# A change to a kernel

A Trainium2 kernel in Tile. Each change is traced through the code before it is run; then its result is given, and at the end why.

## The inputs

From the reference program:

~~~python
kernel_name = 'mk_conv_preact_d4_conv_nchw384_098fb3'
~~~

The reference program's inputs, by name, type and shape:

~~~text
x: float32 [8, 384, 32, 32]
L0_conv_in_proj_w: float32 [1536, 384]
L0_conv_conv_w: float32 [768, 3]
L0_conv_conv_b: float32 [768]
L0_conv_x_proj_w: float32 [56, 768]
L0_conv_dt_proj_w: float32 [768, 24]
L0_conv_dt_proj_b: float32 [768]
L0_conv_A_log: float32 [768, 16]
L0_conv_D: float32 [768]
L0_conv_out_proj_w: float32 [384, 768]
L1_conv_fft_filter: float32 [384, 8, 5]
L1_conv_w_in: float32 [384, 384]
L1_conv_w_dw: float32 [384, 1, 3, 3]
L1_conv_w_out: float32 [384, 192]
L2_conv_ln_w: float32 [384]
L2_conv_ln_b: float32 [384]
L2_conv_in_proj_w: float32 [1536, 384]
L2_conv_conv_w: float32 [768, 3]
L2_conv_conv_b: float32 [768]
L2_conv_x_proj_w: float32 [56, 768]
L2_conv_dt_proj_w: float32 [768, 24]
L2_conv_dt_proj_b: float32 [768]
L2_conv_A_log: float32 [768, 16]
L2_conv_D: float32 [768]
L2_conv_out_proj_w: float32 [384, 768]
L2_conv_mlp_w1: float32 [1536, 384]
L2_conv_mlp_b1: float32 [1536]
L2_conv_mlp_w2: float32 [384, 1536]
L2_conv_mlp_b2: float32 [384]
L3_conv_k: float32 [384, 1, 3, 3]
~~~

## The kernel

This version passes the check below. Parts that the changes do not touch are left out, as marked.

~~~python
from collections import deque
from contextlib import ExitStack
import numpy as np
import concourse.bass as bass
import concourse.tile as tile
from concourse import mybir
from concourse._compat import with_exitstack
F32 = mybir.dt.float32
AF = mybir.ActivationFunctionType
ALU = mybir.AluOpType
PSUM = bass.MemoryType.PSUM
DRAM = bass.MemoryType.DRAM
P = 128
B, C, H, W = 8, 384, 32, 32
L = H * W
KC = C // P
DI = 2 * C
ND = DI // P
NS = 16
R = C // 16
DT0 = 2 * NS
RX = DT0 + 1 + R
T = 512
NCH = L // T
FF = 4 * C
NF = FF // P
Q96 = C // 4
PS = 8
GS = C // 32
GN_EPS = 1e-5
LN_EPS = 1e-5
E8 = 8
NSUB = 4
# ... lines 34 to 43 stand in the diff
def _img(ap):
# ... lines 45 to 60 stand in the diff
        live["ps"] += 1
# ... lines 62 to 67 stand in the diff
            if act_set["now"] != "exp":
                nc.scalar.preload_act_table_set(SET_EXP)
                act_set["now"] = "exp"
# ... lines 71 to 76 stand in the diff
    nc.sync.dma_start(selbc, a["c_selbc"])
    sely = const.tile([P, NSUB, 32], F32, name="sely")
    nc.sync.dma_start(sely, a["c_sely"])
    selr = const.tile([P, NSUB, P], F32, name="selr")
    nc.sync.dma_start(selr, a["c_selr"])
    one_row = const.tile([RX, 1], F32, name="one_row")
    nc.sync.dma_start(one_row, a["c_one"])
    eps_gn = const.tile([P, 1], F32, name="eps_gn")
    nc.vector.memset(eps_gn, GN_EPS)
    eps_ln = const.tile([P, 1], F32, name="eps_ln")
    nc.vector.memset(eps_ln, LN_EPS)
# ... lines 88 to 115 stand in the diff
        act(nmean, ps, AF.Copy, scale=-1.0)
        ps_done()
        yield
        dv = wk.tile([P, KC, 1], F32, tag="gdv", name="gdv", bufs=2)
# ... lines 120 to 131 stand in the diff
        return rstd, nbias
    def group_norm(dst, src, k, stats):
        rstd, nbias = stats
# ... lines 135 to 141 stand in the diff
        w["in"] = wk.tile([P, KC, 2 * DI], F32, tag="w_in", name="w_in")
        for k in range(KC):
            nc.sync.dma_start(w["in"][:, k, :], a[pre + "in_proj"][k * P : (k + 1) * P, :])
        w["x"] = wk.tile([P, ND, RX], F32, tag="w_x", name="w_x")
# ... lines 146 to 165 stand in the diff
            return x
        def load_block(b, h, k):
# ... lines 168 to 216 stand in the diff
                nc.gpsimd.tensor_mul(
                    hal[:, :, 0:2], prev, vec[:, :, 0:1].to_broadcast([P, ND, 2])
# ... lines 219 to 273 stand in the diff
                .unsqueeze(0).to_broadcast([NS, E8, 2 * T]),
            )
        def times(s, i, j, engine, in_=None):
            g = s["g", i]
            engine.tensor_mul(
                g, g if in_ is None else in_,
# ... lines 280 to 286 stand in the diff
                nc.tensor.matmul(
                    dA[:, j, :], selr[rows, sub, :], s["dt"][k][rows, :], start=True, stop=True
                )
            if i % PER_K == PER_K - 1:
# ... lines 291 to 298 stand in the diff
                nc.vector.tensor_tensor_scan(
                    h[:, j, :],
                    dA[:, j, :],
                    g[:, j, :],
                    0.0 if s["c"] == 0 else carry[:, q : q + 1],
# ... lines 304 to 440 stand in the diff
        w1out = p1.tile([Q96, 2, C], F32, name="w1out")
        w1dw = p1.tile([Q96, 4, 9], F32, name="w1dw")
        dft = p1.tile([P, P], F32, name="dft")
        idft = p1.tile([P, P], F32, name="idft")
        gain = p1.tile([P, C], F32, name="gain")
        tp = p1.tile([Q96, 4, H + 2, W + 2], F32, name="tp")
        def load_layer1():
            nc.sync.dma_start(w1in, a["l1_w_in"].rearrange("(k p) o -> p k o", p=P))
            nc.sync.dma_start(w1out, a["l1_w_out"].rearrange("(k p) o -> p k o", p=Q96))
            nc.sync.dma_start(w1dw, a["l1_w_dw"].rearrange("(k p) t -> p k t", p=Q96))
            nc.sync.dma_start(dft, a["c_dft"])
            nc.sync.dma_start(idft, a["c_idft"])
            filt = p1.tile([40, C], F32, tag="tpix", name="filt", bufs=2)
            spread = p1.tile([40, P], F32, tag="spec", name="spread", bufs=2)
            nc.sync.dma_start(filt, a["l1_filter"])
            nc.sync.dma_start(spread, a["c_spread"])
            ps = yield from ps_tile("ps_gain")
            nc.tensor.matmul(ps[:, :C], spread, filt, start=True, stop=True)
            nc.vector.tensor_copy(gain, ps[:, :C])
            ps_done()
# ... lines 461 to 467 stand in the diff
            for hb in range(H // PS):
                xl = p1.tile([P, KC, 2, P], F32, tag="xl", name="xl")
                for k in range(KC):
                    group_norm(
                        xl[:, k].rearrange("p g (h w) -> p h g w", w=2 * PS),
                        x[:, k, hb * 256 : (hb + 1) * 256].rearrange(
                            "p (h g w) -> p h g w", g=2, w=2 * PS
                        ),
                        k,
# ... lines 477 to 522 stand in the diff
                        win = tp[:, j, 16 * hf + t // 3 : 16 * hf + t // 3 + 16,
# ... lines 524 to 559 stand in the diff
        ln_w, ln_b, b1, b2 = (
            vec2[:, 0:3], vec2[:, 3:6], vec2[:, 6 : 6 + NF], vec2[:, 18:21],
# ... lines 562 to 641 stand in the diff
            for k in range(KC):
                for hf in range(2):
                    rows = slice(hf * 512, (hf + 1) * 512)
# ... lines 645 to 653 stand in the diff
                            dw3[:, k, t : t + 1],
                            _img(ps),
# ... lines 656 to 667 stand in the diff
    y, x = np.meshgrid(np.arange(PS), np.arange(PS), indexing="ij")
    rows, spread = [], []
    for l in range(PS // 2 + 1):
        for k in range(PS):
            phase = 2 * np.pi * (k * y + l * x) / PS
            own = l in (0, PS // 2)
            if own and k in (0, PS // 2):
                basis = [np.cos(phase) / PS]
            elif own and k > PS // 2:
                continue
            else:
# ... lines 679 to 690 left out
    spread = np.concatenate([np.stack(spread)] * 2)
    selbc = np.zeros((DT0, 2, NS, E8))
# ... lines 693 to 714 left out
def _blocks(v, p=P):
    v = v.reshape(-1, p, v.shape[1] if v.ndim > 1 else 1)
    return np.ascontiguousarray(v.transpose(1, 0, 2))
def kernel(**inputs):
    import concourse.bacc as bacc
    from concourse.bass_utils import run_bass_kernel_spmd
    g = {k: np.asarray(v) for k, v in inputs.items()}
    def t(v):
        return np.ascontiguousarray(v.T)
    arrays = {"x": np.ascontiguousarray(g["x"].reshape(B, C, L))}
    for n, pre in (("l0_", "L0_conv_"), ("l2_", "L2_conv_")):
        for m in ("in_proj", "out_proj"):
            arrays[n + m] = t(g[f"{pre}{m}_w"])
        xw = g[f"{pre}x_proj_w"]
        arrays[n + "x_proj"] = t(np.concatenate([xw[R:], np.zeros((1, DI), xw.dtype), xw[:R]]))
        arrays[n + "dt_proj"] = np.concatenate(
# ... lines 731 to 738 stand in the diff
    arrays["l1_w_in"] = t(g["L1_conv_w_in"])
    arrays["l1_w_out"] = t(g["L1_conv_w_out"])
    arrays["l1_w_dw"] = np.ascontiguousarray(g["L1_conv_w_dw"].reshape(C, 9))
    arrays["l1_filter"] = t(g["L1_conv_fft_filter"].reshape(C, 40))
    arrays["l2_mlp_w1"] = np.ascontiguousarray(
        g["L2_conv_mlp_w1"].reshape(NF, P, KC, P).transpose(0, 3, 2, 1)
    )
    arrays["l2_mlp_w2"] = np.ascontiguousarray(
        g["L2_conv_mlp_w2"].reshape(KC, P, NF, P).transpose(0, 3, 2, 1)
    )
    arrays["l23_vec"] = np.concatenate(
# ... lines 750 to 759 left out
        axis=1,
# ... lines 761 to 772 left out
~~~

## The check

Each version is built for the chip and then run in the instruction-level simulator with its race detector on. The run must end, and the outputs must be finite and agree with the reference within bounds. A version can fail by a data race, a semaphore race, a deadlock, NaN or inf, wrong values, a read of memory that it has not written, or a refusal by the build. The simulator fills memory that was never written with NaN and refuses most reads of bytes that still belong to an earlier tile. Tile gives a tile its slot at its first write; tiles of one tag take their slots in the order in which the code first writes them, while other ready work may be reordered; a deadlock over slots is found when the kernel is built.

## Change 1, to the kernel above

~~~diff
--- before.py
+++ after.py
@@ -34,10 +34,12 @@
 PAIRS = [(k, s, jp) for k in range(ND) for s in range(NSUB) for jp in range(2)]
 NPAIR = len(PAIRS)
 PER_K = NPAIR // ND
+NH = ND // 2
 AHEAD = 4
-END_RATE = 2
-NDT = 8
-NBANK = 2
+NG = 8
+NDT = 7
+NBANK = 3
+PE_STEP, DVE_STEP = 2.8, 0.9
 SET_EXP = "natural_log_exp_and_others"
 def _flat(ap):
     return ap.rearrange("p a b -> p (a b)")
@@ -45,16 +47,39 @@
     return ap.rearrange("p (h w) -> p h w", w=W)
 def _pool_pair(i):
     return i % 2 == 1
+class Lane:
+    def __init__(self, steps):
+        self.of = deque()
+        self.done, self.steps = 0, steps
+    def add(self, gen):
+        self.of.append(gen)
+    def step(self):
+        while self.of:
+            if next(self.of[0], self) is not self:
+                self.done += 1
+                return
+            self.of.popleft()
 @with_exitstack
 def tile_conv_preact_d4(ctx: ExitStack, tc: tile.TileContext, a: dict, out: bass.AP):
     nc = tc.nc
+    ctx.enter_context(tc.manual_schedule())
     const = ctx.enter_context(tc.tile_pool(name="const", bufs=1))
     dram = ctx.enter_context(tc.tile_pool(name="dram", bufs=1, space=DRAM))
     wk = ctx.enter_context(tc.tile_pool(name="wk", bufs=1))
     psg = ctx.enter_context(tc.tile_pool(name="psg", bufs=NBANK, space=PSUM))
-    psa = ctx.enter_context(tc.tile_pool(name="psa", bufs=2, space=PSUM))
-    psy = ctx.enter_context(tc.tile_pool(name="psy", bufs=2, space=PSUM))
+    psa = ctx.enter_context(tc.tile_pool(name="psa", bufs=1, space=PSUM))
+    psy = ctx.enter_context(tc.tile_pool(name="psy", bufs=1, space=PSUM))
     live = {"ps": 0, "dt": 0}
+    cost = {"pe": 0.0, "dve": 0.0}
+    def mm(out_, lhsT, rhs, start=True, stop=True):
+        cost["pe"] += 0.86 * rhs.free_size() / 512
+        nc.tensor.matmul(out_, lhsT, rhs, start=start, stop=stop)
+    def stt(out_, in0, scalar, in1, op0, op1):
+        cost["dve"] += 0.2 + 1.05e-3 * in0.free_size()
+        nc.vector.scalar_tensor_tensor(out_, in0, scalar, in1, op0, op1)
+    def dve(op, out_, *args):
+        cost["dve"] += 0.15 + 1.05e-3 * args[0].free_size()
+        getattr(nc.vector, op)(out_, *args)
     def ps_tile(name):
         while live["ps"] >= NBANK:
             yield
@@ -62,6 +87,28 @@
         return psg.tile([P, 512], F32, tag="ps", name=name)
     def ps_done():
         live["ps"] -= 1
+    def pipe(units, deep=2):
+        flying = []
+        units = deque(units)
+        while units or flying:
+            for f in list(flying):
+                if f["stages"]:
+                    f["stages"].popleft()(f["ps"])
+                if f["bank"] and (not f["stages"] or f["stages"][0] is None):
+                    f["bank"] = False
+                    ps_done()
+                    if f["stages"]:
+                        f["stages"].popleft()
+                if not f["stages"]:
+                    flying.remove(f)
+            if units and live["ps"] < NBANK and sum(f["bank"] for f in flying) < deep:
+                name, stages = units.popleft()
+                live["ps"] += 1
+                ps = psg.tile([P, 512], F32, tag="ps", name=name)
+                stages[0](ps)
+                flying.append({"stages": deque(stages[1:]), "ps": ps, "bank": True})
+            if units or flying:
+                yield
     act_set = {"now": None}
     def act(out_, in_, func, **kw):
         if func in (AF.Exp, AF.Ln):
@@ -71,6 +118,9 @@
         elif func not in (AF.Identity, AF.Copy, AF.Square, AF.Abs):
             act_set["now"] = func
         nc.scalar.activation(out_, in_, func, **kw)
+    def rsqrt(out_, in_, eps):
+        act(out_, in_, AF.Ln, bias=eps)
+        act(out_, out_, AF.Exp, scale=-0.5)
     gmat = const.tile([P, KC, C], F32, name="gmat")
     nc.sync.dma_start(gmat, a["c_group"].rearrange("(k p) c -> p k c", p=P))
     selbc = const.tile([DT0, 2, P], F32, name="selbc")
@@ -88,28 +138,33 @@
     ln_mean = const.tile([P, P], F32, name="ln_mean")
     nc.vector.memset(ln_mean, 1.0 / C)
     carry = const.tile([P, 2 * NPAIR], F32, name="carry")
+    dAs = psa.tile([P, 2, 2, T], F32, name="dA")
     x_mid = dram.tile([B, C, L], F32, name="x_mid")
     def group_stats(block):
         st = wk.tile([P, KC, 2, 6], F32, tag="st", name="st", bufs=2)
         mv = wk.tile([P, KC, 2], F32, tag="mv", name="mv", bufs=2)
         for h in range(2):
             for k in range(KC):
+                cost["dve"] += 0.7
                 nc.vector.bn_stats(st[:, k, h, :], block(h, k))
                 yield
         for k in range(KC):
             nc.vector.bn_aggr(mv[:, k, :], _flat(st[:, k]))
+        yield
         def group_mean(v):
             ps = yield from ps_tile("ps_gn")
             for m in range(KC):
                 ks = [k for k in range(KC) if abs(k - m) <= 1]
                 for k in ks:
-                    nc.tensor.matmul(
+                    mm(
                         ps[:, m : m + 1],
                         gmat[:, k, m * P : (m + 1) * P],
                         v[:, k, :],
                         start=k == ks[0],
                         stop=k == ks[-1],
                     )
+            cost["pe"] += 1.2
+            yield
             return ps[:, 0:KC].unsqueeze(2)
         ps = yield from group_mean(mv[:, :, 0:1])
         nmean = wk.tile([P, KC, 1], F32, tag="gnm", name="gnm", bufs=2)
@@ -120,12 +175,12 @@
         nc.gpsimd.tensor_add(dv, mv[:, :, 0:1], nmean)
         nc.gpsimd.tensor_mul(dv, dv, dv)
         nc.gpsimd.tensor_add(dv, dv, mv[:, :, 1:2])
+        yield
         ps = yield from group_mean(dv)
+        rstd = wk.tile([P, KC, 1], F32, tag="grstd", name="grstd", bufs=3)
+        rsqrt(rstd, ps, eps_gn)
+        ps_done()
         yield
-        rstd = wk.tile([P, KC, 1], F32, tag="grstd", name="grstd", bufs=3)
-        act(rstd, ps, AF.Sqrt, bias=eps_gn)
-        ps_done()
-        nc.vector.reciprocal(rstd, rstd)
         nbias = wk.tile([P, KC, 1], F32, tag="gnb", name="gnb", bufs=3)
         nc.gpsimd.tensor_mul(nbias, nmean, rstd)
         yield
@@ -135,7 +190,7 @@
         act(dst, src, AF.Identity, scale=rstd[:, k, :], bias=nbias[:, k, :])
     def load_mamba(pre):
         w = {}
-        w["vec"] = wk.tile([P, ND, 5], F32, tag="w_vec", name="w_vec")
+        w["vec"] = wk.tile([P, ND, 4], F32, tag="w_vec", name="w_vec")
         nc.sync.dma_start(w["vec"], a[pre + "vec"])
         w["A"] = wk.tile([P, 2 * NPAIR], F32, tag="w_A", name="w_A")
         nc.sync.dma_start(w["A"], a[pre + "A"])
@@ -146,20 +201,21 @@
         nc.sync.dma_start(w["x"], a[pre + "x_proj"].rearrange("(d p) r -> p d r", p=P))
         w["dt"] = wk.tile([RX, DI], F32, tag="w_dt", name="w_dt")
         nc.sync.dma_start(w["dt"][DT0:RX, :], a[pre + "dt_proj"])
+        w["D"] = wk.tile([P, ND, P], F32, tag="w_D", name="w_D")
+        nc.sync.dma_start(w["D"], a[pre + "D"].rearrange("d p q -> p d q"))
         w["out"] = wk.tile([P, ND, C], F32, tag="w_out", name="w_out")
         nc.sync.dma_start(w["out"], a[pre + "out_proj"].rearrange("(d p) c -> p d c", p=P))
         act(w["A"], w["A"], AF.Exp)
         nc.vector.tensor_scalar_mul(w["A"], w["A"], -1.0)
         return w
-    def mamba_phase(pre, src, normalise, after_out, tail, load_more, after_chunk=None):
+    def mamba_phase(pre, src, normalise, after_out, tail, load_more, n_end, after_chunk=None):
         w = load_mamba(pre)
         vec = w["vec"]
         A = w["A"]
         stats = {}
         xt_of = {}
-        xf_next = {}
         def load_half(b, h):
-            x = wk.tile([P, KC, T], F32, tag="xf", name="xf", bufs=2)
+            x = wk.tile([P, KC, T], F32, tag="xf", name="xf")
             nc.sync.dma_start(
                 x, src[b, :, h * T : (h + 1) * T].rearrange("(k p) l -> p k l", p=P)
             )
@@ -168,49 +224,73 @@
             x = wk.tile([P, T], F32, tag="spm", name="xk", bufs=2)
             nc.sync.dma_start(x, src[b, k * P : (k + 1) * P, h * T : (h + 1) * T])
             return x
+        def project(s, d, at):
+            def run(ps):
+                for k in range(KC):
+                    mm(
+                        ps,
+                        w["in"][:, k, at + d * P : at + (d + 1) * P],
+                        s["xn"][:, k, :],
+                        start=k == 0,
+                        stop=k == KC - 1,
+                    )
+            return run
+        def gates(s):
+            z = s["z"] = [
+                wk.tile([P, NH, T], F32, tag="z", name="z", bufs=2) for _ in range(2)
+            ]
+            def evict(d):
+                return lambda ps: act(z[d // NH][:, d % NH, :], ps, AF.Copy)
+            yield from pipe(
+                ("ps_z", [project(s, d, DI), evict(d)]) for d in range(ND)
+            )
+            for h in range(2):
+                act(_flat(z[h]), _flat(z[h]), AF.Silu)
+            yield
         def front(s):
             b, c = s["b"], s["c"]
+            s["xn"] = load_half(b, c)
             if c == 0:
-                s["xn"] = load_half(b, 0)
+                kept = [load_block(b, 1, k) for k in range(2)]
+                yield
                 stats[b] = yield from group_stats(
-                    lambda h, k: s["xn"][:, k, :] if h == 0 else load_block(b, 1, k)
+                    lambda h, k: s["xn"][:, k, :] if h == 1
+                    else kept[k] if k < 2 else load_block(b, 1, k)
                 )
             else:
-                s["xn"] = load_half(b, c)
+                yield
+                yield
             xn = s["xn"]
             for k in range(KC):
                 group_norm(xn[:, k, :], xn[:, k, :], k, stats[b])
             yield
             if normalise:
                 yield from normalise(xn)
-            u = s["u"] = wk.tile([P, ND, T], F32, tag="u", name="u", bufs=2)
-            xt = xt_of[c] = wk.tile([P, ND, 2], F32, tag="xt", name="xt", bufs=2)
-            for d in range(ND):
-                ps = yield from ps_tile("ps_in")
-                for k in range(KC):
-                    nc.tensor.matmul(
-                        ps,
-                        w["in"][:, k, d * P : (d + 1) * P],
-                        xn[:, k, :],
-                        start=k == 0,
-                        stop=k == KC - 1,
-                    )
-                act(
-                    u[:, d, :], ps, AF.Identity, scale=vec[:, d, 2:3], bias=vec[:, d, 3:4]
-                )
-                if c < NCH - 1:
-                    act(xt[:, d, :], ps[:, T - 2 : T], AF.Copy)
-                for j in (1, 2):
-                    nc.vector.scalar_tensor_tensor(
-                        u[:, d, j:T],
-                        ps[:, 0 : T - j],
-                        vec[:, d, 2 - j : 3 - j],
-                        u[:, d, j:T],
-                        ALU.mult,
-                        ALU.add,
-                    )
-                ps_done()
-                yield
+            while s["n"] > 1 and "free" not in chunks[s["n"] - 2]:
+                yield
+            uh = s["u"] = [
+                wk.tile([P, NH, T], F32, tag="u", name="u", bufs=4) for _ in range(2)
+            ]
+            u = [uh[d // NH][:, d % NH, :] for d in range(ND)]
+            if c < NCH - 1:
+                xt = xt_of[c] = wk.tile([P, ND, 2], F32, tag="xt", name="xt")
+            def tap(d):
+                def run(ps):
+                    act(u[d], ps, AF.Identity, scale=vec[:, d, 2:3], bias=vec[:, d, 3:4])
+                    if c < NCH - 1:
+                        act(xt[:, d, :], ps[:, T - 2 : T], AF.Copy)
+                return run
+            def taps(d):
+                def run(ps):
+                    for j in (1, 2):
+                        stt(
+                            u[d][:, j:T], ps[:, 0 : T - j], vec[:, d, 2 - j : 3 - j],
+                            u[d][:, j:T], ALU.mult, ALU.add,
+                        )
+                return run
+            yield from pipe(
+                ("ps_in", [project(s, d, 0), tap(d), taps(d)]) for d in range(ND)
+            )
             if c > 0:
                 prev = xt_of[c - 1]
                 hal = wk.tile([P, ND, 3], F32, tag="hal", name="hal")
@@ -219,55 +299,81 @@
                 )
                 nc.gpsimd.tensor_mul(hal[:, :, 2:3], prev[:, :, 1:2], vec[:, :, 1:2])
                 nc.gpsimd.tensor_add(hal[:, :, 0:1], hal[:, :, 0:1], hal[:, :, 2:3])
-                nc.gpsimd.tensor_add(u[:, :, 0:2], u[:, :, 0:2], hal[:, :, 0:2])
-                yield
-            act(_flat(u), _flat(u), AF.Silu)
+                for h in range(2):
+                    nc.gpsimd.tensor_add(
+                        uh[h][:, :, 0:2], uh[h][:, :, 0:2],
+                        hal[:, h * NH : (h + 1) * NH, 0:2],
+                    )
+                yield
+            for h in range(2):
+                act(_flat(uh[h]), _flat(uh[h]), AF.Silu)
             yield
             ps = yield from ps_tile("ps_x")
             for d in range(ND):
-                nc.tensor.matmul(
-                    ps[:RX, :], w["x"][:, d, :], u[:, d, :], start=d == 0, stop=d == ND - 1
-                )
+                mm(ps[:RX, :], w["x"][:, d, :], u[d], start=d == 0, stop=d == ND - 1)
+                if d == NH - 1:
+                    yield
+            yield
             dbc = wk.tile([RX, T], F32, tag="dbc", name="dbc")
             act(dbc, ps[:RX, :], AF.Identity, bias=one_row)
             ps_done()
             yield
-            s["bc"] = wk.tile([P, 2, T], F32, tag="bc", name="bc", bufs=2)
-            for j in range(2):
-                ps = yield from ps_tile("ps_bc")
-                nc.tensor.matmul(ps, selbc[:, j, :], dbc[0:DT0, :], start=True, stop=True)
-                act(s["bc"][:, j, :], ps, AF.Copy)
-                ps_done()
-            yield
-            s["dt"], s["dud"] = [], []
-            for d in range(ND):
-                while live["dt"] >= NDT:
+            bc = s["bc"] = wk.tile([P, 2, T], F32, tag="bc", name="bc", bufs=2)
+            s["dt"], s["dud"] = [None] * ND, [None] * ND
+            def spread(j):
+                return [
+                    lambda ps: mm(ps, selbc[:, j, :], dbc[0:DT0, :]),
+                    lambda ps: act(bc[:, j, :], ps, AF.Copy),
+                ]
+            def step_dt(d):
+                m, dt, du = {}, {}, {}
+                def product(ps):
+                    mm(ps, w["dt"][DT0:RX, d * P : (d + 1) * P], dbc[DT0:RX, :])
+                def log(ps):
+                    v = m[0] = wk.tile([P, T], F32, tag="spm", name="spm", bufs=2)
+                    act(v, ps, AF.Abs)
+                    act(v, v, AF.Exp, scale=-1.0)
+                    act(v, v, AF.Ln, bias=1.0)
+                def plus(ps):
+                    v = s["dt"][d] = wk.tile([P, T], F32, tag="dt", name="dt", bufs=NDT)
+                    stt(v, ps, 0.0, m[0], ALU.max, ALU.add)
+                def times_u(ps):
+                    v = du[0] = wk.tile([P, T], F32, tag="du", name="du", bufs=2)
+                    nc.gpsimd.tensor_mul(v, s["dt"][d], u[d])
+                def spill(ps):
+                    to = dram.tile(
+                        [2, NSUB * E8, 2, T], F32, tag="dud", name="dud", bufs=2 * ND
+                    )
+                    s["dud"][d] = to
+                    for j in range(4):
+                        nc.sync.dma_start(
+                            to[j // 2, :, j % 2, :], du[0][32 * j : 32 * (j + 1), :]
+                        )
+                return [product, log, plus, None, times_u, spill]
+            yield from pipe([("ps_bc", spread(j)) for j in range(2)])
+            yield
+            def when_free():
+                for d in range(ND):
+                    while live["dt"] >= NDT:
+                        yield None
+                    live["dt"] += 1
+                    yield ("ps_dt", step_dt(d))
+            todo = when_free()
+            flying = []
+            for unit in todo:
+                if unit is not None:
+                    flying.append(pipe([unit]))
+                while True:
+                    flying = [f for f in flying if next(f, f) is not f]
                     yield
-                live["dt"] += 1
-                ps = yield from ps_tile("ps_dt")
-                nc.tensor.matmul(
-                    ps, w["dt"][DT0:RX, d * P : (d + 1) * P], dbc[DT0:RX, :],
-                    start=True, stop=True,
-                )
-                m = wk.tile([P, T], F32, tag="spm", name="spm", bufs=2)
-                act(m, ps, AF.Abs)
-                act(m, m, AF.Exp, scale=-1.0)
-                act(m, m, AF.Ln, bias=1.0)
-                yield
-                dt = wk.tile([P, T], F32, tag="dt", name="dt", bufs=NDT)
-                s["dt"].append(dt)
-                nc.vector.scalar_tensor_tensor(dt, ps, 0.0, m, ALU.max, ALU.add)
-                ps_done()
-                du = wk.tile([P, T], F32, tag="du", name="du", bufs=2)
-                nc.gpsimd.tensor_mul(du, dt, u[:, d, :])
-                to = dram.tile([2, NSUB * E8, 2, T], F32, tag="dud", name="dud", bufs=2 * ND)
-                s["dud"].append(to)
-                for j in range(4):
-                    nc.sync.dma_start(to[j // 2, :, j % 2, :], du[32 * j : 32 * (j + 1), :])
+                    if len(flying) < 3:
+                        break
+            while flying:
+                flying = [f for f in flying if next(f, f) is not f]
                 yield
         def begin(s, i):
             k, sub, jp = PAIRS[i]
-            t = s["g", i] = wk.tile([P, 2, T], F32, tag="g", name="g", bufs=7)
+            t = s["g", i] = wk.tile([P, 2, T], F32, tag="g", name="g", bufs=NG)
             nc.sync.dma_start(
                 _flat(t),
                 s["dud"][k][jp, E8 * sub : E8 * (sub + 1)].rearrange("e j t -> e (j t)")
@@ -280,7 +386,7 @@
                 s["bc"][:, j, :].unsqueeze(1).to_broadcast([P, 2, T]),
             )
         def decay(s, i):
-            dA = s["dA", i] = psa.tile([P, 2, T], F32, tag="dA", name="dA")
+            dA = dAs[:, i % 2]
             k, sub, jp = PAIRS[i]
             for j in range(2):
                 rows = slice(32 * (2 * jp + j), 32 * (2 * jp + j + 1))
@@ -291,8 +397,12 @@
                 live["dt"] -= 1
             for j in range(2):
                 act(dA[:, j, :], dA[:, j, :], AF.Exp, scale=A[:, 2 * i + j : 2 * i + j + 1])
+        def keep(s, i, copy):
+            if s["c"] < NCH - 1:
+                h = s["g", i] if _pool_pair(i) else dAs[:, i % 2]
+                copy(carry[:, 2 * i : 2 * i + 2].unsqueeze(2), h[:, :, T - 1 : T])
         def scan(s, i):
-            g, dA = s["g", i], s["dA", i]
+            g, dA = s["g", i], dAs[:, i % 2]
             h = g if _pool_pair(i) else dA
             for j in range(2):
                 q = 2 * i + j
@@ -304,137 +414,124 @@
                     ALU.mult,
                     ALU.add,
                 )
-            if s["c"] < NCH - 1:
-                eng = nc.gpsimd if _pool_pair(i) else nc.vector
-                eng.tensor_copy(carry[:, 2 * i : 2 * i + 2].unsqueeze(2), h[:, :, T - 1 : T])
             if not _pool_pair(i):
+                keep(s, i, nc.vector.tensor_copy)
                 times(s, i, 1, nc.vector, dA)
+        def after_scan(s, i):
+            if _pool_pair(i):
+                keep(s, i, lambda o, v: act(o, v, AF.Copy))
+                times(s, i, 1, nc.gpsimd)
         def gather(s, i):
             k, sub, _ = PAIRS[i]
             if sub == 0:
                 s["y", k] = psy.tile([P, T], F32, tag="y", name="y")
+                nc.tensor.matmul(
+                    s["y", k], w["D"][:, k, :], s["u"][k // NH][:, k % NH, :],
+                    start=True, stop=False,
+                )
             for j in range(4):
                 nc.tensor.matmul(
                     s["y", k][32 * j : 32 * (j + 1), :],
                     sely[:, sub, :],
                     s["g", i - 1 + j // 2][:, j % 2, :],
-                    start=sub == 0,
+                    start=False,
                     stop=sub == NSUB - 1,
                 )
-            del s["g", i], s["g", i - 1], s["dA", i], s["dA", i - 1]
-        def back(s, d):
-            u = s["u"]
-            ps = yield from ps_tile("ps_z")
-            for k in range(KC):
-                nc.tensor.matmul(
-                    ps,
-                    w["in"][:, k, DI + d * P : DI + (d + 1) * P],
-                    s["xn"][:, k, :],
-                    start=k == 0,
-                    stop=k == KC - 1,
-                )
-            yield
-            act(ps, ps, AF.Silu)
-            nc.vector.scalar_tensor_tensor(
-                u[:, d, :], u[:, d, :], vec[:, d, 4:5], s["y", d], ALU.mult, ALU.add
+            del s["g", i], s["g", i - 1]
+        def gate(s, k):
+            nc.vector.tensor_mul(
+                s["u"][k // NH][:, k % NH, :], s["y", k], s["z"][k // NH][:, k % NH, :]
             )
-            nc.vector.tensor_mul(u[:, d, :], u[:, d, :], ps)
-            ps_done()
         xs = {}
         def out_proj(s):
             b, c = s["b"], s["c"]
             if c == 0:
                 x = xs[b] = wk.tile([P, KC, L], F32, tag="x", name="x")
                 nc.sync.dma_start(x, src[b].rearrange("(k p) l -> p k l", p=P))
-            for m in range(KC):
-                ps = yield from ps_tile("ps_out")
-                for d in range(ND):
-                    nc.tensor.matmul(
-                        ps,
-                        w["out"][:, d, m * P : (m + 1) * P],
-                        s["u"][:, d, :],
-                        start=d == 0,
-                        stop=d == ND - 1,
-                    )
-                yield
-                after_out(s, xs[b], m, ps)
-                ps_done()
+            def part(m, h):
+                def run(ps):
+                    for d in range(h * NH, (h + 1) * NH):
+                        mm(
+                            ps, w["out"][:, d, m * P : (m + 1) * P],
+                            s["u"][h][:, d % NH, :], start=d == 0, stop=d == ND - 1,
+                        )
+                return run
+            yield from pipe(
+                (
+                    "ps_out",
+                    [part(m, 0), part(m, 1), lambda ps, m=m: after_out(s, xs[b], m, ps)],
+                )
+                for m in range(KC)
+            )
             s["free"] = True
-        chunks = [{"b": b, "c": c} for b in range(B) for c in range(NCH)]
-        def run(gen):
-            for _ in gen:
-                pass
-        def in_turn(gens):
+        chunks = [{"b": b, "c": c, "n": b * NCH + c} for b in range(B) for c in range(NCH)]
+        def run(*gens):
             for gen in gens:
-                yield from gen
+                for _ in gen:
+                    pass
         def finish(s):
             yield from out_proj(s)
             if after_chunk:
                 yield from after_chunk(s, xs)
             if s["c"] == NCH - 1:
                 yield from tail(s["b"], xs)
-        class Lane:
-            def __init__(self):
-                self.of = deque()
-            def step(self, times=1):
-                while times > 0 and self.of:
-                    if next(self.of[0], self) is self:
-                        self.of.popleft()
-                    else:
-                        times -= 1
-        run(in_turn([load_more(), front(chunks[0])]))
+        run(load_more(), front(chunks[0]))
         steps = [(s, i) for s in chunks for i in range(NPAIR)]
+        total = len(steps)
+        fronts, ends = Lane(36), Lane(n_end)
+        credit = {"pe": 0.0, "dve": 0.0}
+        def beside(n, i):
+            for key, more in (("pe", PE_STEP), ("dve", DVE_STEP)):
+                credit[key] = min(credit[key] + more, 2 * more)
+            lanes = [fronts, ends]
+            lanes.sort(key=lambda f: f.done / f.steps)
+            for lane in lanes:
+                if lane.of and min(credit.values()) > 0:
+                    cost.update(pe=0.0, dve=0.0)
+                    lane.step()
+                    for key in credit:
+                        credit[key] -= cost[key]
         for t in range(AHEAD):
             begin(*steps[t])
         for t in range(2):
             times(*steps[t], 0, nc.gpsimd)
         decay(*steps[0])
-        fronts, backs, ends = Lane(), Lane(), Lane()
-        total = len(steps)
-        def front_when_free(n):
-            while n > 1 and "free" not in chunks[n - 2]:
-                yield
-            yield from front(chunks[n])
-        def after(t):
-            s, i = steps[t]
-            gather(s, i)
-            k, sub, _ = PAIRS[i]
-            if sub == NSUB - 1:
-                backs.of.append(back(s, k))
-                if k == ND - 1:
-                    while backs.of:
-                        everyone(False)
-                    ends.of.append(finish(s))
-        def everyone(more=True):
-            backs.step()
-            if more or live["ps"] >= NBANK:
-                fronts.step()
-                ends.step(END_RATE)
         for t in range(total):
             s, i = steps[t]
             n = t // NPAIR
-            if i == 0 and n + 1 < len(chunks):
-                fronts.of.append(front_when_free(n + 1))
+            if i == 0:
+                fronts.done = ends.done = 0
+                fronts.add(gates(s))
+                if n + 1 < len(chunks):
+                    fronts.add(front(chunks[n + 1]))
             if i == NPAIR - AHEAD:
                 while fronts.of:
-                    everyone()
+                    fronts.step()
+                    ends.step()
             if t + AHEAD < total:
                 begin(*steps[t + AHEAD])
+            if t > 0:
+                after_scan(*steps[t - 1])
             if t + 2 < total:
                 times(*steps[t + 2], 0, nc.gpsimd)
-            if t > 0 and _pool_pair(steps[t - 1][1]):
-                times(*steps[t - 1], 1, nc.gpsimd)
             if t + 1 < total:
                 decay(*steps[t + 1])
             scan(s, i)
+            if t > 2:
+                p, q = steps[t - 3]
+                if q % PER_K == PER_K - 1:
+                    gate(p, q // PER_K)
+                    if q == NPAIR - 1:
+                        ends.add(finish(p))
+            beside(n, i)
             if t > 1 and i % 2 == 1:
-                after(t - 2)
-            everyone()
-        if _pool_pair(steps[-1][1]):
-            times(*steps[-1], 1, nc.gpsimd)
-        after(total - 1)
-        while backs.of or ends.of:
-            everyone()
+                gather(*steps[t - 2])
+        after_scan(*steps[-1])
+        gather(*steps[-1])
+        gate(steps[-1][0], ND - 1)
+        ends.add(finish(steps[-1][0]))
+        while ends.of:
+            ends.step()
     with ExitStack() as ph:
         p1 = ph.enter_context(tc.tile_pool(name="p1", bufs=1))
         w1in = p1.tile([P, KC, C], F32, name="w1in")
@@ -461,7 +558,38 @@
             nc.gpsimd.memset(tp.rearrange("p k h w -> p (k h w)"), 0.0)
         def residual0(s, x, m, ps):
             xc = x[:, m, s["c"] * T : (s["c"] + 1) * T]
-            nc.vector.tensor_add(xc, ps, xc)
+            dve("tensor_add", xc, ps, xc)
+        def patch_pair(xl, hb, pp):
+            got = {}
+            def pixels(ps):
+                for k in range(KC):
+                    mm(
+                        ps[:, :C], xl[:, k, pp, :], w1in[:, k, :],
+                        start=k == 0, stop=k == KC - 1,
+                    )
+            def keep_pixels(ps):
+                got["t"] = p1.tile([P, C], F32, tag="tpix", name="tpix", bufs=2)
+                act(got["t"], ps[:, :C], AF.Copy)
+            def frequencies(ps):
+                mm(ps[:, :C], dft, got["t"])
+            def filtered(ps):
+                got["s"] = p1.tile([P, C], F32, tag="spec", name="spec", bufs=2)
+                dve("tensor_mul", got["s"], ps[:, :C], gain)
+            def back(ps):
+                for j in range(4):
+                    mm(
+                        ps[:Q96, j * P : (j + 1) * P], got["s"][:, j * Q96 : (j + 1) * Q96],
+                        idft,
+                    )
+            def keep_back(ps):
+                for j in range(4):
+                    act(
+                        tp[:, j, 1 + PS * hb : 1 + PS * (hb + 1),
+                           1 + 2 * PS * pp : 1 + 2 * PS * (pp + 1)],
+                        ps[:Q96, j * P : (j + 1) * P].rearrange("p (h w) -> p h w", w=2 * PS),
+                        AF.Copy,
+                    )
+            return ("ps_t", [pixels, keep_pixels, frequencies, filtered, back, keep_back])
         def layer1(b, xs):
             x = xs[b]
             gn = yield from group_stats(lambda h, k: x[:, k, h * 512 : (h + 1) * 512])
@@ -477,46 +605,10 @@
                         gn,
                     )
                 yield
-                for pp in range(2):
-                    ps = yield from ps_tile("ps_t")
-                    for k in range(KC):
-                        nc.tensor.matmul(
-                            ps[:, :C], xl[:, k, pp, :], w1in[:, k, :],
-                            start=k == 0, stop=k == KC - 1,
-                        )
-                    tpix = p1.tile([P, C], F32, tag="tpix", name="tpix", bufs=2)
-                    act(tpix, ps[:, :C], AF.Copy)
-                    ps_done()
-                    yield
-                    ps = yield from ps_tile("ps_f")
-                    nc.tensor.matmul(ps[:, :C], dft, tpix, start=True, stop=True)
-                    spec = p1.tile([P, C], F32, tag="spec", name="spec", bufs=2)
-                    nc.vector.tensor_mul(spec, ps[:, :C], gain)
-                    ps_done()
-                    yield
-                    ps = yield from ps_tile("ps_i")
-                    for j in range(4):
-                        nc.tensor.matmul(
-                            ps[:Q96, j * P : (j + 1) * P],
-                            spec[:, j * Q96 : (j + 1) * Q96],
-                            idft,
-                            start=True,
-                            stop=True,
-                        )
-                    for j in range(4):
-                        act(
-                            tp[:, j, 1 + PS * hb : 1 + PS * (hb + 1),
-                               1 + 2 * PS * pp : 1 + 2 * PS * (pp + 1)],
-                            ps[:Q96, j * P : (j + 1) * P].rearrange(
-                                "p (h w) -> p h w", w=2 * PS
-                            ),
-                            AF.Copy,
-                        )
-                    ps_done()
-                    yield
+                yield from pipe(patch_pair(xl, hb, pp) for pp in range(2))
             for hf in range(2):
-                gate = {}
-                for j in (0, 2, 1, 3):
+                gate = p1.tile([Q96, 2, 512], F32, tag="acc", name="gate")
+                for j in range(4):
                     ps = yield from ps_tile("ps_dw")
                     acc = _img(ps[:Q96, :])
                     for t in range(9):
@@ -524,36 +616,34 @@
                                  t % 3 : t % 3 + W]
                         if t == 0:
                             act(acc, win, AF.Copy, scale=w1dw[:, j, 0:1])
+                        else:
+                            stt(
+                                _img(gate[:, j, :]) if j < 2 and t == 8 else acc,
+                                win, w1dw[:, j, t : t + 1], acc, ALU.mult, ALU.add,
+                            )
+                        if t % 2 == 0:
                             yield
-                        else:
-                            nc.vector.scalar_tensor_tensor(
-                                acc, win, w1dw[:, j, t : t + 1], acc, ALU.mult, ALU.add
+                    if j >= 2:
+                        dve("tensor_mul", gate[:, j - 2, :], ps[:Q96, :], gate[:, j - 2, :])
+                    ps_done()
+                    if j == 1:
+                        act(_flat(gate), _flat(gate), AF.Gelu)
+                rows = slice(hf * 512, (hf + 1) * 512)
+                def outward(m):
+                    def run(ps):
+                        for j in range(2):
+                            mm(
+                                ps, w1out[:, j, m * P : (m + 1) * P], gate[:, j, :],
+                                start=j == 0, stop=j == 1,
                             )
-                        if t == 4:
-                            yield
-                    if j < 2:
-                        gate[j] = p1.tile([Q96, 512], F32, tag="acc", name="acc", bufs=3)
-                        act(gate[j], ps[:Q96, :], AF.Gelu)
-                    else:
-                        nc.vector.tensor_mul(gate[j - 2], gate[j - 2], ps[:Q96, :])
-                    ps_done()
-                    yield
-                rows = slice(hf * 512, (hf + 1) * 512)
-                for m in range(KC):
-                    ps = yield from ps_tile("ps_o1")
-                    for j in range(2):
-                        nc.tensor.matmul(
-                            ps, w1out[:, j, m * P : (m + 1) * P], gate[j],
-                            start=j == 0, stop=j == 1,
-                        )
-                    yield
-                    nc.vector.tensor_add(x[:, m, rows], ps, x[:, m, rows])
-                    ps_done()
+                    return [run, lambda ps: dve("tensor_add", x[:, m, rows], ps, x[:, m, rows])]
+                yield
+                yield from pipe(("ps_o1", outward(m)) for m in range(KC))
+                yield
                 nc.sync.dma_start(
                     x_mid[b, :, rows].rearrange("(k p) l -> p k l", p=P), x[:, :, rows]
                 )
-                yield
-        mamba_phase("l0_", a["x"], None, residual0, layer1, load_layer1)
+        mamba_phase("l0_", a["x"], None, residual0, layer1, load_layer1, 46)
     with ExitStack() as ph:
         p2 = ph.enter_context(tc.tile_pool(name="p2", bufs=1))
         vec2 = p2.tile([P, 48], F32, name="vec2")
@@ -562,80 +652,104 @@
         )
         dw3 = vec2[:, 21:48].rearrange("p (k t) -> p k t", t=9)
         TH = T // 2
+        NFH = NF // 2
         def load_vec2():
             nc.sync.dma_start(vec2, a["l23_vec"])
             yield
         def layer_norm(xn):
             ps = yield from ps_tile("ps_ln")
             for k in range(KC):
-                nc.tensor.matmul(ps, ln_mean, xn[:, k, :], start=k == 0, stop=k == KC - 1)
+                mm(ps, ln_mean, xn[:, k, :], start=k == 0, stop=k == KC - 1)
             yield
             for k in range(KC):
-                nc.vector.tensor_sub(xn[:, k, :], xn[:, k, :], ps)
+                dve("tensor_sub", xn[:, k, :], xn[:, k, :], ps)
             ps_done()
             yield
             ps = yield from ps_tile("ps_lv")
             for k in range(KC):
                 sq = wk.tile([P, T], F32, tag="spm", name="sq", bufs=2)
                 act(sq, xn[:, k, :], AF.Square)
-                nc.tensor.matmul(ps, ln_mean, sq, start=k == 0, stop=k == KC - 1)
-                yield
-            act(ps, ps, AF.Sqrt, bias=eps_ln)
-            yield
-            nc.vector.reciprocal(ps, ps)
+                yield
+                mm(ps, ln_mean, sq, start=k == 0, stop=k == KC - 1)
+            yield
+            rsqrt(ps, ps, eps_ln)
+            yield
             for k in range(KC):
-                nc.vector.scalar_tensor_tensor(
-                    xn[:, k, :], xn[:, k, :], ln_w[:, k : k + 1], ps, ALU.mult, ALU.mult
-                )
+                stt(xn[:, k, :], xn[:, k, :], ln_w[:, k : k + 1], ps, ALU.mult, ALU.mult)
+            ps_done()
+            yield
+            for k in range(KC):
                 act(xn[:, k, :], xn[:, k, :], AF.Identity, bias=ln_b[:, k : k + 1])
-            ps_done()
             yield
         def keep_t(s, x, m, ps):
             if m == 0:
-                s["t"] = p2.tile([P, KC, T], F32, tag="t3", name="t3")
-            act(s["t"][:, m, :], ps, AF.Copy)
+                s["t"] = []
+            s["t"].append(p2.tile([P, T], F32, tag="t", name="t", bufs=4))
+            act(s["t"][m], ps, AF.Copy)
         def mlp(s, xs):
             x = xs[s["b"]]
             for half in range(2):
                 cols = slice(half * TH, (half + 1) * TH)
                 h1 = p2.tile([P, NF, TH], F32, tag="big", name="h1")
-                for f in range(0, NF, 2):
-                    ps = (yield from ps_tile("ps_up")).rearrange("p (q t) -> p q t", t=TH)
-                    for q in range(2):
-                        wf = p2.tile([P, KC, P], F32, tag="mw1", name="mw1", bufs=3)
-                        nc.sync.dma_start(wf, a["l2_mlp_w1"][f + q])
-                        for k in range(KC):
-                            nc.tensor.matmul(
-                                ps[:, q, :], wf[:, k, :], s["t"][:, k, cols],
-                                start=k == 0, stop=k == KC - 1,
+                w1, w2 = {}, {}
+                def load_up(f):
+                    w1[f] = p2.tile([P, KC, P], F32, tag="mw1", name="mw1", bufs=4)
+                    nc.sync.dma_start(w1[f], a["l2_mlp_w1"][f])
+                def load_down(m, g):
+                    w2[m, g] = p2.tile([P, NFH, P], F32, tag="mw2", name="mw2", bufs=3)
+                    nc.sync.dma_start(w2[m, g], a["l2_mlp_w2"][m][:, g * NFH : (g + 1) * NFH, :])
+                def up(f):
+                    def run(ps):
+                        for q in range(2):
+                            if f + 2 + q < NF:
+                                load_up(f + 2 + q)
+                            for k in range(KC):
+                                mm(
+                                    ps[:, q * TH : (q + 1) * TH], w1[f + q][:, k, :],
+                                    s["t"][k][:, cols], start=k == 0, stop=k == KC - 1,
+                                )
+                    def evict(ps):
+                        for q in range(2):
+                            act(
+                                h1[:, f + q, :], ps[:, q * TH : (q + 1) * TH], AF.Identity,
+                                bias=b1[:, f + q : f + q + 1],
                             )
-                    yield
-                    for q in range(2):
-                        act(h1[:, f + q, :], ps[:, q, :], AF.Gelu, bias=b1[:, f + q : f + q + 1])
-                    ps_done()
-                    yield
-                for m in range(KC):
-                    wm = p2.tile([P, NF, P], F32, tag="mw2", name="mw2", bufs=2)
-                    nc.sync.dma_start(wm, a["l2_mlp_w2"][m])
-                    ps = yield from ps_tile("ps_dn")
-                    for f in range(NF):
-                        nc.tensor.matmul(
-                            ps[:, :TH], wm[:, f, :], h1[:, f, :],
-                            start=f == 0, stop=f == NF - 1,
-                        )
-                    yield
-                    at = s["c"] * T + half * TH
-                    xc = x[:, m, at : at + TH]
-                    nc.vector.scalar_tensor_tensor(
-                        xc, ps[:, :TH], b2[:, m : m + 1], xc, ALU.add, ALU.add
-                    )
-                    ps_done()
-                    yield
+                    return [run, evict]
+                for f in range(2):
+                    load_up(f)
+                yield
+                yield from pipe(("ps_up", up(f)) for f in range(0, NF, 2))
+                todo = [(m, g) for m in range(KC) for g in range(2)]
+                for q in range(2):
+                    load_down(*todo[q])
+                for q in range(2):
+                    part = _flat(h1[:, q * NFH : (q + 1) * NFH, :])
+                    act(part, part, AF.Gelu)
+                yield
+                def down(m):
+                    def sum_up(g):
+                        def run(ps):
+                            q = todo.index((m, g)) + 2
+                            if q < len(todo):
+                                load_down(*todo[q])
+                            for f in range(NFH):
+                                mm(
+                                    ps[:, :TH], w2[m, g][:, f, :], h1[:, g * NFH + f, :],
+                                    start=g == 0 and f == 0, stop=g == 1 and f == NFH - 1,
+                                )
+                        return run
+                    def add(ps):
+                        at = s["c"] * T + half * TH
+                        xc = x[:, m, at : at + TH]
+                        stt(xc, ps[:, :TH], b2[:, m : m + 1], xc, ALU.add, ALU.add)
+                    return [sum_up(0), sum_up(1), add]
+                yield from pipe(("ps_dn", down(m)) for m in range(KC))
         def layer3(b, xs):
             x = xs[b]
             gn = yield from group_stats(lambda h, k: x[:, k, h * 512 : (h + 1) * 512])
             xp = p2.tile([P, KC, H + 2, W + 2], F32, tag="big", name="xp")
             nc.gpsimd.memset(xp.rearrange("p k h w -> p (k h w)"), 0.0)
+            yield
             for k in range(KC):
                 group_norm(xp[:, k, 1 : H + 1, 1 : W + 1], _img(x[:, k, :]), k, gn)
             yield
@@ -645,9 +759,9 @@
                     ps = yield from ps_tile("ps_c3")
                     act(ps, x[:, k, rows], AF.Copy)
                     yield
-                    acc = p2.tile([P, 512], F32, tag="acc", name="acc", bufs=2)
+                    acc = p2.tile([P, T], F32, tag="t", name="acc", bufs=4)
                     for t in range(9):
-                        nc.vector.scalar_tensor_tensor(
+                        stt(
                             _img(acc) if t == 8 else _img(ps),
                             xp[:, k, 16 * hf + t // 3 : 16 * hf + t // 3 + 16,
                                t % 3 : t % 3 + W],
@@ -656,12 +770,12 @@
                             ALU.mult,
                             ALU.add,
                         )
-                        if t == 4:
+                        if t % 2 == 1:
                             yield
                     ps_done()
+                    yield
                     nc.sync.dma_start(out[b, k * P : (k + 1) * P, rows], acc)
-                    yield
-        mamba_phase("l2_", x_mid, layer_norm, keep_t, layer3, load_vec2, mlp)
+        mamba_phase("l2_", x_mid, layer_norm, keep_t, layer3, load_vec2, 50, mlp)
 def _constants():
     ch = np.arange(C) // GS
     group = (ch[:, None] == ch[None, :]) / GS
@@ -731,8 +845,9 @@
             [g[f"{pre}dt_proj_b"].reshape(1, DI), t(g[f"{pre}dt_proj_w"])]
         )
         arrays[n + "vec"] = np.concatenate(
-            [_blocks(g[pre + m]) for m in ("conv_w", "conv_b", "D")], axis=2
+            [_blocks(g[pre + m]) for m in ("conv_w", "conv_b")], axis=2
         )
+        arrays[n + "D"] = np.stack([np.diag(v) for v in g[pre + "D"].reshape(ND, P)])
         arrays[n + "A"] = np.ascontiguousarray(
             g[pre + "A_log"].reshape(ND, 4, NSUB, E8, NS).transpose(4, 3, 0, 2, 1)
         ).reshape(P, 2 * NPAIR)
~~~

### Trace

1. Hunks in order.
- Constants: `NH`=3, `NG`=8, `NDT` 8→7, `NBANK` 2→3.
- `Lane`, `tc.manual_schedule()`; `psa` and `psy` go to bufs=1; wrappers `mm`, `stt`, `dve`.
- `pipe`: stages a unit over one "ps" bank.
- `rsqrt` as Ln then Exp; `dAs` becomes one PSUM tile [P,2,2,T].
- `group_stats`: yields, `rsqrt` from PSUM. `w_vec` has 4 columns, new `w_D`.
- `xf` goes from bufs=2 to 1; `gates` with tag "z" bufs=2.
- `front`: `kept` blocks in "spm", a new lambda for `group_stats`, "u" halves bufs=4, "xt" bufs=1, dt stages.
- `decay`, `keep` and `scan` use `dAs[:, i % 2]`; `after_scan` is new.
- `gather` seeds y with the D matmul; `gate` replaces `back`; `out_proj` piped; new main loop.
- Layer 1: `patch_pair`, one `gate` tile. Layer 2: `layer_norm`, "t" bufs=4, piped MLP; `layer3` `acc` shares "t".
- Host: `vec` loses D, diagonal `D` array added.

2. PSUM space. `psg` is 3 × 2 KiB = 3 banks. `dAs` is 2·2·512·4 = 8192 B = 4 banks. `psy` is 1 bank. The total is 8 of 8, which fits.

3. SBUF growth per partition. `z` +12 KiB, `u` 4×6 = 24 KiB as before, `xf` −6, `g` +4, `dt` −2, `w_D` +3: `wk` grows 11 KiB. `p1` "acc" goes 6→4. `p2`: t 6+4→8, mw1 4.5→6, mw2 12→9, so −3.5.
Phase 1: const about 10.6 KiB; `wk`: w_in 18, w_x 1.4, w_dt 3, w_D 3, w_out 9, w_A 0.4, xf 6, spm 4, z 12, u 24, dbc 2, bc 8, dt 14, du 4, g 32, x 12, small tiles about 1 = 153.8; `p1`: 4.5+3+0.2+1+1.5+18.1+3+3+3+4 = 41.3. Sum about 205.7 KiB, near the 208 KiB limit, so in bytes:
- const 4608+1024+512+2048+512+384+96 = 9184, which corrects 10.6 KiB to 9.0.
- `wk` 18432+1376+3072+3072+9216+384+6144+4096+12288+24576+2048+8192+14336+4096+32768+12288 = 156384, plus about 1100 small = 157484.
- `p1` 4608+3072+160+1024+1536+18496+3072+3072+3072+4096 = 42208.
The sum is 208876 of about 212992 B, leaving some 4 KB. Phase 2's `p2` is 192+13872+8192+6144+9216 = 37616, smaller still.

4. Which data does `group_stats` see? It calls `bn_stats(st[:, k, h, :], block(h, k))` for h = 0, 1. The old lambda gave `s["xn"][:, k, :] if h == 0 else load_block(b, 1, k)`. The new one reads `s["xn"][:, k, :] if h == 1 else kept[k] if k < 2 else load_block(b, 1, k)`. For h=0: k=0,1 are `kept`, second half of the image; k=2 is `load_block(b,1,2)`, second half. For h=1: `xn` = `load_half(b, 0)`, first half. Both halves are covered, only swapped, and `bn_aggr` merges two equal groups symmetrically. "spm" bufs=2: the third load waits for `kept[0]`, whose `bn_stats` is issued before it. No fault.

5. `xf` with one slot. At i==0 the lane gets `gates(s)` and then `front(next)`. `Lane.step` runs `of[0]` to exhaustion first, so all `project(s, d, DI)` reads of `s["xn"]` are issued before the next `load_half`. The load waits on earlier instructions only.

6. Tag "z", 2 slots, 2 tiles per chunk. `gates(s)` for chunk n starts in `beside` at its i=0. The previous chunk's last `gate` is issued when `steps[t-3]` has q=47, i.e. at i=2. `z[0]` of chunk n-1 is freed by gates k=0..2, long before. `z[1]` of chunk n is first written by `evict(3)`; it needs chunk n-1's `z[1]`, last read by `gate(p, 5)` at i=2. `pipe` per step: step 1 projects d=0; step 2 evicts 0, projects 1; `evict(3)` comes at step 5. One lane step per `beside` at most puts that at i≥4, after i=2. The order holds.

7. `psy` with one slot. `gather(t-2)` at odd i allocates y when `sub == 0`. PAIRS: i = 8k+2·sub+jp, gathers run for odd indices 1,3,5,7. Index 7 is gathered at t=9; `gate` for q=7 runs at t=10; index 9 (sub 0, next k) is gathered at t=11. The gate's read comes before the new write. At the end, t=total−1 gathers index 45, then `gather(steps[-1])` and `gate(…, 5)` follow.

8. PSUM bits in `gather`. The D matmul has `start=True` over all 128 partitions and 512 columns, setting every bit; the `start=False` matmuls add. The Trainium skill, PSUM — Partial Sum Buffer, states that a matmul without the first flag accumulates where the bit is set. `diag(D)` times u gives D·u. u[k] still holds the Silu output, since `gate(k)` overwrites it later. Correct.

9. `dAs` parity. At t: `after_scan(t-1)`, `decay(t+1)`, `scan(t)`. For even i, `scan` writes h into dA, then `keep` and `times` read it at once; `decay(t+2)` overwrites it on the next trip. For odd i, h lives in g, and `after_scan` copies the carry before `times` overwrites g. NPAIR=48 is even, so parity runs on across chunks. Each `dA[:, j]` is its own bank, so the row-tile writes do not share one.

10. Tag "xt", now `wk.tile([P, ND, 2], tag="xt")` with one slot, allocated only for c=0. It is read by the halo of c=1 in the next `front`, before image b+1's c=0 writes it. Closed by lane order.

11. "u" 4 slots: `front(n)` waits for `"free"` in chunk n−2, set after `out_proj`'s pipe. `ends` steps in the drain at i=44 too. "dt": `live["dt"] >= NDT` guards 7 slots; `decay` has released five by i=39 and six at i=46. At i=44 old holds 1, new needs 6, total 7, so `while fronts.of` ends. "g": `begin(t+4)` with t−3..t+3 live at odd t makes 8 = `NG`; t−3 is gathered later in that same trip but has its own slot.

12. dt stages. `[product, log, plus, None, times_u, spill]`: the bank is released after `plus`, the None popped. Units are added at least a step apart, at most three fly and older units run first, so `plus(d)` precedes `log(d+2)` on "spm" and `spill(d)` precedes `times_u(d+2)` on "du". `stt(v, ps, 0.0, m[0])` has one PSUM input.

13. `patch_pair` reuses one bank: `frequencies` and `back` restart with `start=True` after the readers; Tile tracks those on the tile. In the depthwise part, j<2 ends in `gate[:, j]`, Gelu covers both after j=1, and j=2,3 multiply. Same maths.

14. MLP weights. "mw1" 4 slots: run(f=0) loads 2, 3; run(2) loads 4 into the slot of 0, already read. "mw2" 3 slots: todo 0,1 preloaded; `sum_up(0)` of m=0 loads 2. Next step: m=0 g=1 loads 3 into slot of 0, consumed; then m=1 starts, g=0 loads 4 into slot of 1, just consumed. Next: (1,1) loads 5 after (1,0). The late-bound `cols`, `h1` are used within their half. "t": three tiles per chunk, four slots, `acc` after the MLP in the same lane.

15. `rsqrt`: exp(−0.5·ln(v+eps)) is the same function. How `manual_schedule` treats dependencies lies in the builder. Bank waits: `live["ps"]` caps three banks, and both lanes release theirs in drains.

16. No certain fault was found. The residual risks are the tight SBUF total and slot order under the fixed schedule. The riskiest new access is `evict(3)` into `z[1]`, closed by `gate(p, q // PER_K)` at i=2 coming before lane step 5. The forecast is a pass.

Verdict before the run: it passes the check (chance of passing: 66 in 100).

### Result

The version passed the check.

## Why change 1 passed

A near version deadlocked:

~~~text
DeadlockException: Deadlock detected!
Tile u_3735 (needed by I-3755, InstActivation from kernel.py::120) is waiting for a slot of tag 'u' (without tag= or offset=, a tile's tag is its name) of pool 'wk' (bufs=4); all of that tag's slots are held by u_1636, u_1637, u_2332, u_2333.
Tile ps_in_3782 (needed by I-3783, InstMatmult from kernel.py::76) is waiting for a slot of tag 'ps' of pool 'psg' (bufs=3); all of that tag's slots are held by ps_dw_3753, ps_in_3738, ps_in_3757.
[cut]
~~~

From that version to this one:

~~~diff
--- before.py
+++ after.py
@@ -267,4 +267,6 @@
             if normalise:
                 yield from normalise(xn)
+            while s["n"] > 1 and "free" not in chunks[s["n"] - 2]:
+                yield
             uh = s["u"] = [
                 wk.tile([P, NH, T], F32, tag="u", name="u", bufs=4) for _ in range(2)
@@ -462,5 +464,6 @@
                 for m in range(KC)
             )
-        chunks = [{"b": b, "c": c} for b in range(B) for c in range(NCH)]
+            s["free"] = True
+        chunks = [{"b": b, "c": c, "n": b * NCH + c} for b in range(B) for c in range(NCH)]
         def run(*gens):
             for gen in gens:
@@ -505,6 +508,5 @@
                 while fronts.of:
                     fronts.step()
-                    if live["ps"] >= NBANK:
-                        ends.step()
+                    ends.step()
             if t + AHEAD < total:
                 begin(*steps[t + AHEAD])
~~~

Tag "u" was the likeliest place to break. `bufs=4` with two tiles per chunk holds two chunks. `front` of chunk n is issued during chunk n−1's scan, so its slots must be chunk n−2's, whose last readers are the `out_proj` matmuls on `s["u"][h]`.

The deciding rule comes from the message and the code: with no slot of its tag free, a tile's first write waits until one is released, so, in the order that `tc.manual_schedule()` fixes, the reads that release it must not stand behind that write or behind work that waits for it. `while s["n"] > 1 and "free" not in chunks[s["n"] - 2]: yield` ensures this, since `s["free"] = True` follows the `ps_out` pipe. The old kernel had the same wait in `front_when_free`. The unconditional `ends.step()` lets the wait end inside the drain (its removal alone: not run).

The near version lacked the wait. I-3755, likely `tap`, needs u_3735 while four u tiles are live. ps_in_3738 and ps_in_3757 stay held, and ps_dw_3753 of `layer1` holds the third bank, so I-3783 cannot start. `ps_dw` suggests `ends` was still in an earlier tail, with the freeing `out_proj` likely queued behind it. `tc.manual_schedule()` fixes each engine's order, so those later matmuls could not pass I-3783. The message is cut before the cycle closes.

On a chip. No chip run of this version is shown, and a pass in the simulator leaves that open.

The trace in hindsight. Step 11 decided it: it named the `"free"` wait on chunk n−2 and the `ends` steps in the drain, though in two sentences and without running the slots by hand. Step 16 ranked `evict(3)` into `z[1]` as the riskiest access, while the near version's deadlock lies on "u". Step 3's sums recount correctly to 208876 B, resting on an estimated 1100 B of small tiles (about 960 with 32-byte padding) and an approximate limit. Step 15 left `manual_schedule` open, its code not being printed. The result settles that the SBUF total fits and that the slot order builds and runs in the simulator.

To carry over. When a Tile kernel interleaves generators by hand and a tag holds only two chunks, check that the last reads of chunk n−2's tiles are issued before the first write of chunk n's. Check also that every drain loop steps the lane that issues those reads.
